# A change to a kernel

A Trainium2 kernel in raw Bass. Each change is traced through the code before it is run; then its result is given, and at the end why.

## The inputs

The reference program's inputs, by name, type and shape:

~~~text
x: float32 [16, 100, 512]
ctx_2048: float32 [16, 361, 512]
mask_1xSxS2_ff0: float32 [1, 100, 361]
L0_attn_w_q: float32 [512, 512]
L0_attn_w_k: float32 [512, 512]
L0_attn_w_v: float32 [512, 512]
L0_attn_w_o: float32 [512, 512]
L0_xattn_Wq: float32 [512, 2048]
L0_xattn_bq: float32 [2048]
L0_xattn_Wk: float32 [512, 512]
L0_xattn_bk: float32 [512]
L0_xattn_Wv: float32 [512, 512]
L0_xattn_bv: float32 [512]
L0_xattn_Wo: float32 [2048, 512]
L0_xattn_qn_w: float32 [128]
L0_xattn_kn_w: float32 [128]
L0_ffn_router_w: float32 [512, 8]
L0_ffn_router_b: float32 [8]
L0_ffn_expert_w: float32 [8, 512, 512]
L0_ffn_expert_b: float32 [8, 512]
L0_ffn_proj_w: float32 [512, 512]
L0_ffn_proj_b: float32 [512]
L0_ffn_norm_w: float32 [512]
~~~

## The kernel

This version passes the check below. Parts that the changes do not touch are left out, as marked.

~~~python
from contextlib import ExitStack
import concourse.bass as bass
from concourse import mybir
F32 = mybir.dt.float32
F32R = mybir.dt.float32r
U32 = mybir.dt.uint32
BF16 = mybir.dt.bfloat16
I32 = mybir.dt.int32
ALU = mybir.AluOpType
ACT = mybir.ActivationFunctionType
AX = mybir.AxisListType
P = 128
B, S, D = 16, 100, 512
DC = D // P
# ... lines 15 to 19 left out
XH, XKV, XHD = 16, 4, 128
XG = XH // XKV
SE = 361
KC, KT = 3, 121
SEP = KC * KT
SEQ = SE + 1
# ... lines 26 to 31 stand in the diff
def wait(eng, sem, value):
    if not isinstance(value, int) or value > 0:
        eng.wait_ge(sem, value)
def product3(eng, out, lhi, llo, rhi, rlo, terms, first=True, last=True):
# ... lines 36 to 38 left out
    for c in terms:
        for l, r in ((lhi, rhi), (lhi, rlo), (llo, rhi)):
            mm = eng.matmul(out, lhsT=l(c), rhs=r(c), start=first and k == 0, stop=last and k == n - 1)
            k += 1
    return mm
def self_attention_phase(nc, sem, x_nat, xT, w_q, w_k, w_v, w_o, Wq, bq, qn_w, kn_w, causal, ident, x1_d, q_d):
    with ExitStack() as ctx:
        def sb(name, shape, dt=F32):
            return ctx.enter_context(nc.sbuf_tensor(name, shape, dt))
# ... lines 48 to 57 left out
        stage = sb("a_stage", [P, 2, DC, D])
# ... lines 59 to 79 left out
        junk = sb("a_junk", [S, XG * XHD])
# ... lines 81 to 83 left out
        bank = [ctx.enter_context(nc.psum_tensor(f"a_bank{k}", [P, 512], F32)) for k in range(8)]
        s_bank = bank[0:SR]
        consts, w_raw, w_hi, w_lo = sem("a_consts"), [sem("a_w_raw0"), sem("a_w_raw1")], sem("a_w_hi"), sem("a_w_lo")
# ... lines 87 to 93 left out
        pt_done, pt_ev, v_done, v_ev = sem("pt_done"), sem("pt_ev"), sem("v_done"), sem("v_ev")
# ... lines 95 to 101 left out
        pieces = [(w_v, wvh[:], wvl[:]), (w_o, woh[:], wol[:])]
# ... lines 103 to 257 left out
        def _(act):
            def split_hi(n):
                act.wait_ge(w_raw[n % 2], 16 * (n // 2 + 1))
                act.activation(pieces[n][1], stage[:, n % 2], ACT.Copy).then_inc(w_hi, 1)
# ... lines 262 to 322 left out
        def _(dve):
            def split_lo(n):
                dve.wait_ge(w_hi, n + 1)
                dve.tensor_tensor(pieces[n][2], stage[:, n % 2], pieces[n][1].bitcast(F32),
                                  ALU.subtract).then_inc(w_lo, 1)
# ... lines 328 to 369 left out
            def body(i, par, pair):
# ... lines 371 to 413 left out
                if front:
                    dve.wait_ge(oT_hi, i + 1)
                    dve.tensor_tensor(oTl[:].rearrange("p c t -> p (c t)"), bank[7][:, 0:DC * S],
                                      oTh[:].bitcast(F32).rearrange("p c t -> p (c t)"),
                                      ALU.subtract).then_inc(oT_lo, 1)
# ... lines 419 to 421 left out
                if front:
# ... lines 423 to 430 left out
                    wait(dve, x1_out, 16 * i)
# ... lines 432 to 444 left out
        def _(pool):
# ... lines 446 to 452 left out
            def body(i, par, pair):
# ... lines 454 to 471 left out
                if front:
                    pool.wait_ge(mv_set, i + 1)
                    pool.tensor_tensor(rstd[:], mv[:, 1:2], ln_eps_s[0:S, :], ALU.add).then_inc(rstd_set, 1)
# ... lines 475 to 484 stand in the diff
        bv_s = sb("b_bv", [P, XKV])
        half_s = sb("b_half", [P, XG])
        rms_eps_s = sb("b_rms_eps", [P, XG])
# ... lines 488 to 503 stand in the diff
        pTh, pTl = sb("b_pTh", [KT, KC, XG * S], F32R), sb("b_pTl", [KT, KC, XG * S], F32R)
        oTh, oTl = sb("b_oTh", [P, XKV, XG * S], F32R), sb("b_oTl", [P, XKV, XG * S], F32R)
        x1_s, y_s = sb("b_x1", [S, D]), sb("b_y", [S, D])
        stat, mv, rstd = sb("b_stat", [S, 6]), sb("b_mv", [S, 2]), sb("b_rstd", [S, 1])
        bank = [ctx.enter_context(nc.psum_tensor(f"b_bank{k}", [P, 512], F32)) for k in range(8)]
        s_bank, t_bank, o_bank, kv_bank, y_bank = bank[0:2], bank[2:4], bank[4], bank[5:7], bank[7]
        consts, set_up = sem("b_consts"), sem("b_set_up")
        w_raw, w_hi, w_lo = [sem("b_w_raw0"), sem("b_w_raw1")], sem("b_w_hi"), sem("b_w_lo")
# ... lines 512 to 515 left out
        o_done, o_hi, o_lo = sem("b_o_done"), sem("b_o_hi"), sem("b_o_lo")
        v_done, v_hi, v_lo = sem("b_v_done"), sem("b_v_hi"), sem("b_v_lo")
        k_done, k_ev, k_ss, k_rs, k_rdy = sem("k_done"), sem("k_ev"), sem("k_ss"), sem("k_rs"), sem("k_rdy")
        kt_done, kt_hi, kt_lo = sem("kt_done"), sem("kt_hi"), sem("kt_lo")
        y_done, ysum, stat_set, mv_set = sem("b_y_done"), sem("b_ysum"), sem("b_stat_set"), sem("b_mv_set")
        rstd_set, x2_rdy, x1_in, x2_out = sem("b_rstd_set"), sem("x2_rdy"), sem("x1_in"), sem("x2_out")
# ... lines 522 to 527 stand in the diff
        logits_s, rank_s, cst = router_logits(stage), router_ranks(stage), route_consts(stage)
        pieces = []
        for w, h, l, n in ((Wk, Wkh, Wkl, DC), (Wv, Wvh, Wvl, DC), (Wo, Woh, Wol, XH)):
            pieces += [(w[:, c:c + 2], h[:, c:c + 2], l[:, c:c + 2]) for c in range(0, n, 2)]
# ... lines 532 to 554 left out
        def _(sp):
            def load_ctx(jn, c):
                if c == 0:
                    wait(sp, ctx_lo, 3 * jn)
                if c == 2:
                    sp.wait_ge(ctx_lo, 3 * jn + 1)
                src = ctxT[bass.ds(KC * jn + c, 1)].rearrange("a p c t -> p (a c) t")
                sp.dma_start(ctxr[:, c % 2], src).then_inc(ctx_in[c % 2], 16)
            def load_q(n, slot, free):
                wait(sp, s_done, free)
                src = q_d[bass.ds(n, 1)].rearrange("a p h t -> p (a h) t")
                sp.dma_start(q_s[:, slot].bitcast(F32), src).then_inc(q_in[slot], 16)
            def load_weights(n):
                if n >= 2:
                    sp.wait_ge(w_lo, n - 1)
                sp.dma_start(stage[:, n % 2], pieces[n][0]).then_inc(w_raw[n % 2], 16)
# ... lines 571 to 573 left out
            sp.dma_start(bk_s[:], bk.partition_broadcast(KT)).then_inc(consts, 16)
            sp.dma_start(ident_s[:], ident).then_inc(consts, 16)
            load_ctx(0, 1)
            load_q(0, 0, 0)
            sp.dma_start(mask_s[:], mask).then_inc(consts, 16)
            sp.dma_start(bv_s[:], bv).then_inc(consts, 16)
# ... lines 580 to 582 left out
            def body(j, par):
                first, last, past = kinds(j)
                if not past:
# ... lines 586 to 589 left out
                    if not last:
# ... lines 591 to 593 left out
                    if first:
                        load_weights(KV_PIECES + 2)
# ... lines 596 to 601 stand in the diff
                        load_weights(KV_PIECES + 5)
                    wait(sp, ysum, j)
                    sp.dma_start(x1_s[:], x1_d[bass.ds(j, 1)].rearrange("a t d -> t (a d)")).then_inc(x1_in, 16)
                if not past and not last:
                    load_q(4 * j + 4, 0, 16 * j + 12)
                if not first:
                    sp.wait_ge(x2_rdy, j)
                    sp.dma_start(x2_d[bass.ds(j - 1, 1)].rearrange("a t d -> t (a d)"), y_s[:]).then_inc(x2_out, 16)
                if first:
                    load_weights(KV_PIECES + 6)
                    load_weights(KV_PIECES + 7)
                    sp.wait_ge(w_lo, len(pieces))
                    sp.dma_start(rw_s, router_w).then_inc(router_in, 16)
                    sp.dma_start(rb_s, router_b.partition_broadcast(S)).then_inc(router_in, 16)
                    sp.dma_start(cst, route_c).then_inc(router_in, 16)
            over_batches(sp, body)
        @block.tensor
        def _(pe):
            def scores(j, s, h, par):
# ... lines 621 to 624 left out
                wait(pe, t_rdy, 16 * j + 4 * s + h - 1)
# ... lines 626 to 629 left out
            def transpose_probs(n, s, c):
                if c == 0:
                    pe.wait_ge(p_rdy, 4 * n + 4)
                    wait(pe, pt_lo, 3 * n)
# ... lines 634 to 639 left out
            def values_product(n, kv, j):
# ... lines 641 to 643 left out
                wait(pe, o_lo, n)
                cols = slice(kv * XHD, (kv + 1) * XHD)
                product3(pe, o_bank[:, 0:XG * S], lambda c: Vh[:, c, cols], lambda c: Vl[:, c, cols],
                         lambda c: pTh[:, c, :], lambda c: pTl[:, c, :], range(KC)).then_inc(o_done, 1)
            def values(j, c):
                if c == 2 and not (isinstance(j, int) and j == 0):
                    pe.wait_ge(v_lo, 3 * j + 1)
                product3(pe, value_bank(j, c)[0:KT, :], lambda i: ctxh[:, c, i, :], lambda i: ctxl[:, c, i, :],
                         lambda i: Wvh[:, i, :], lambda i: Wvl[:, i, :], range(DC)).then_inc(v_done, 1)
            def keys(jn, c, chunks=range(DC)):
                if chunks[0] == 0:
                    pe.wait_ge(ctx_lo, 3 * jn + c + 1)
                    if c < 2:
                        wait(pe, v_lo, 3 * (jn - 1) + c + 2)
# ... lines 658 to 672 left out
            def output(j, kv, heads=range(XG)):
                if heads[0] == 0:
                    pe.wait_ge(o_lo, 4 * j + kv + 1)
                if kv == 0 and heads[0] == 0:
                    wait(pe, ysum, j)
                mm = product3(pe, y_bank[0:S, :], lambda h: oTh[:, kv, h * S:(h + 1) * S],
                              lambda h: oTl[:, kv, h * S:(h + 1) * S], lambda h: Woh[:, XG * kv + h, :],
                              lambda h: Wol[:, XG * kv + h, :], heads, first=kv == 0 and heads[0] == 0,
                              last=kv == XKV - 1 and heads[-1] == XG - 1)
# ... lines 682 to 704 left out
            def body(j, par):
                first, last, past = kinds(j)
                for s in range(1 if past else 4):
# ... lines 708 to 733 left out
                    if s >= 2 and first:
                        pe.wait_ge(w_lo, KV_PIECES + 2 * (s - 1))
# ... lines 736 to 755 left out
                elif first:
                    pe.wait_ge(w_lo, len(pieces))
            over_batches(pe, body)
        @block.scalar
        def _(act):
            def split_hi(n):
                act.wait_ge(w_raw[n % 2], 16 * (n // 2 + 1))
                act.activation(pieces[n][1], stage[:, n % 2], ACT.Copy).then_inc(w_hi, 1)
            def keys_hi(jn, c, par):
                act.wait_ge(kt_done, 3 * jn + c + 1)
                act.activation(kTh[:, par, :, c * KT:(c + 1) * KT],
                               kv_bank[KEY_T_BANK[c]][:, 0:XKV * KT].rearrange("d (k t) -> d k t", k=XKV),
                               ACT.Copy).then_inc(kt_hi, 1)
            def values_hi(j, c):
                act.wait_ge(v_done, 3 * j + c + 1)
                act.activation(Vh[:, c, :], value_bank(j, c)[0:KT, :], ACT.Copy).then_inc(v_hi, 1)
            def probs_hi(n, c):
                act.wait_ge(pt_done, 3 * n + c + 1)
                act.activation(pTh[:, c, :], t_bank[c % 2][0:KT, 0:XG * S], ACT.Copy).then_inc(pt_hi, 1)
# ... lines 775 to 779 left out
            def x2_transposed(b):
                act.wait_ge(rt_done, b + 1)
                wait(act, lg_done, b)
# ... lines 783 to 788 stand in the diff
            for c in range(KC):
                values_hi(0, c)
                keys_hi(0, c, 0)
            def body(j, par):
                first, last, past = kinds(j)
                for s in range(1 if past else 4):
# ... lines 795 to 803 left out
                        exponent(j, s, 3)
# ... lines 805 to 810 stand in the diff
                        act.activation(oTh[:, kv, :], o_bank[:, 0:XG * S], ACT.Identity,
                                       bias=bv_s[:, kv:kv + 1]).then_inc(o_hi, 1)
                    if s == 0 and now and not first:
                        for c in range(KC):
                            values_hi(j, c)
                    if s in (2, 3) and not last:
                        keys_hi(j + 1, s - 2, 1 - par)
                    if s == 3 and not last:
# ... lines 819 to 823 left out
        def _(dve):
            def split_lo(n):
                dve.wait_ge(w_hi, n + 1)
                dve.tensor_tensor(pieces[n][2], stage[:, n % 2], pieces[n][1].bitcast(F32),
                                  ALU.subtract).then_inc(w_lo, 1)
            def key_squares(jn, c):
# ... lines 830 to 832 left out
                dve.tensor_tensor(kn[:, c % 2, :], key_bank(jn, c)[0:KT, :], bk_s[:], ALU.add).then_inc(k_ev, 1)
                wait(dve, k_ss, 3 * jn + c)
# ... lines 835 to 846 left out
            def keys_lo(jn, c, par):
                dve.wait_ge(kt_hi, 3 * jn + c + 1)
                cols = slice(c * KT, (c + 1) * KT)
                dve.tensor_tensor(kTl[:, par, :, cols],
                                  kv_bank[KEY_T_BANK[c]][:, 0:XKV * KT].rearrange("d (k t) -> d k t", k=XKV),
                                  kTh[:, par, :, cols].bitcast(F32), ALU.subtract).then_inc(kt_lo, 1)
            def values_lo(j, c):
                dve.wait_ge(v_hi, 3 * j + c + 1)
                dve.tensor_tensor(Vl[:, c, :], value_bank(j, c)[0:KT, :], Vh[:, c, :].bitcast(F32),
                                  ALU.subtract).then_inc(v_lo, 1)
            def probs_lo(n, c):
                dve.wait_ge(pt_hi, 3 * n + c + 1)
                dve.tensor_tensor(pTl[:, c, :], t_bank[c % 2][0:KT, 0:XG * S], pTh[:, c, :].bitcast(F32),
                                  ALU.subtract).then_inc(pt_lo, 1)
# ... lines 861 to 870 left out
            dve.memset(rms_eps_s[:], XHD * RMS_EPS).then_inc(set_up, 1)
            dve.memset(ln_eps_s[:], LN_EPS).then_inc(set_up, 1)
            dve.memset(probs[:, :, :, SE:SEP], 0.0).then_inc(set_up, 1)
# ... lines 874 to 890 left out
            def body(j, par):
                first, last, past = kinds(j)
                for s in range(1 if past else 4):
# ... lines 894 to 924 left out
                    if before:
                        kv = (s + 3) % 4
                        dve.wait_ge(o_hi, n)
                        dve.scalar_tensor_tensor(out=oTl[:, kv, :], in0=o_bank[:, 0:XG * S], scalar=bv_s[:, kv:kv + 1],
                                                 in1=oTh[:, kv, :].bitcast(F32), op0=ALU.add,
                                                 op1=ALU.subtract).then_inc(o_lo, 1)
# ... lines 931 to 933 left out
                    if s == 3 and not last:
                        keys_lo(j + 1, 1, 1 - par)
                        keys_lo(j + 1, 2, 1 - par)
# ... lines 937 to 949 stand in the diff
                    add_up(late, B - 1, B, 4)
# ... lines 951 to 958 left out
            def add_up(tmp, b0, b1, before):
# ... lines 960 to 967 left out
                dve.tensor_reduce(rank_s[:, b0:b1], above, AX.X, ALU.add).then_inc(rank_set, 1)
# ... lines 969 to 984 left out
            def apply_norm(j):
                dve.wait_ge(rstd_set, 2 * (j + 1))
                dve.tensor_scalar(y_s[:], y_s[:], mv[:, 0:1], rstd[:, 0:1], ALU.subtract,
                                  ALU.mult).then_inc(x2_rdy, 1)
            over_batches(dve, body)
        @block.gpsimd
        def _(pool):
            def carry_wait(k):
                pool.tensor_tensor(pcarry[:, k:k + 1], half_s[:, 0:1], half_s[:, 0:1], ALU.add)
            def split_ctx(jn, c):
                pool.wait_ge(ctx_in[c % 2], ctx_loads(jn, c))
                wait(pool, v_done, 3 * (jn - 1) + c + 1)
                carry_wait(c)
                pool.tensor_scalar(ctxh[:, c], ctxr[:, c % 2], 1.0, 1.0, ALU.mult, ALU.mult).then_inc(ctx_hi, 1)
                pool.wait_ge(ctx_hi, 3 * jn + c + 1)
                pool.tensor_tensor(ctxl[:, c], ctxr[:, c % 2], ctxh[:, c].bitcast(F32),
                                   ALU.subtract).then_inc(ctx_lo, 1)
            def key_rsqrt(jn, c):
                k = 3 * jn + c
                pool.wait_ge(k_ss, k + 1)
                pool.tensor_tensor(krs[:, c, :], kss[:, c, :], rms_eps_s[0:KT, :], ALU.add).then_inc(k_rs, 1)
                pool.wait_ge(k_rs, 2 * k + 1)
                pool.tensor_tensor(krs[:, c, :], krs[:, c, :], half_s[0:KT, :], ALU.pow).then_inc(k_rs, 1)
# ... lines 1008 to 1018 left out
            for c in range(KC):
                key_rsqrt(0, c)
            def body(j, par):
                first, last, past = kinds(j)
                if not past:
                    normalise(j, 0)
                    if not last:
                        split_ctx(j + 1, 0)
                        split_ctx(j + 1, 1)
                    normalise(j, 1)
                    if not last:
# ... lines 1030 to 1035 stand in the diff
                    pool.wait_ge(mv_set, j)
                    pool.tensor_tensor(rstd[:], mv[:, 1:2], ln_eps_s[0:S, :], ALU.add).then_inc(rstd_set, 1)
                    pool.wait_ge(rstd_set, 2 * j - 1)
                    pool.tensor_tensor(rstd[:], rstd[:], half_s[0:S, 0:1], ALU.pow).then_inc(rstd_set, 1)
                if not past:
# ... lines 1041 to 1048 stand in the diff
    return stage[0:S, 1, 0, P:P + B * E].rearrange("p (b e) -> p b e", e=E)
def route_consts(stage):
    return stage[:, 1, 1, 0:ROUTE_COLS]
def route_const(stage, k):
    return route_consts(stage)[0:S, ROUTE_SPANS[k][0]:ROUTE_SPANS[k][1]]
def feed_forward_phase(nc, sem, stage, rank_set, x2_out, x2_d, y_d, pick_d, expert_w, expert_b, proj_w, proj_b, norm_w,
                       ident, out):
    x2_f = x2_d.rearrange("b s d -> (b s) d")
    out_f = out.rearrange("b s d -> (b s) d")
# ... lines 1058 to 1063 stand in the diff
        half_s = small[:, 0:1]
        ss, rr, rstd = [[small[:, 4 + k * NT + t:5 + k * NT + t] for t in range(NT)] for k in range(3)]
        mv = [small[:, 4 + 3 * NT + 2 * t:6 + 3 * NT + 2 * t] for t in range(NT)]
        shift = [small[:, 4 + 5 * NT + t:5 + 5 * NT + t] for t in range(NT)]
        stat = sb("c_stat", [P, NT, 6])
        nw_s, pb_s, ones_s = stage[:, 0, 0], stage[0:1, 0, 1], stage[:, 1, 0, 0:P]
        x2a = sb("c_x2a", [P, 3, D])
        xg = sb("c_xg", [P, 3, D])
        tok_s, tok_f = sb("c_tok", [P, NJ], U32), sb("c_tok_f", [P, NJ])
        pick_b, pick_s = sb("c_pick_b", [S, B, 4], U32), sb("c_pick", [P, NT, 4], U32)
        te_s, te_f = sb("c_te", [1, NJ], I32), sb("c_te_f", [1, NJ])
        logit, rank = router_logits(stage), router_ranks(stage)
        with ExitStack() as early:
            def rt(name, shape):
                return early.enter_context(nc.sbuf_tensor(name, shape, F32))
# ... lines 1079 to 1087 left out
        eb_s = sb("c_eb", [P, E, D])
        with nc.sbuf_tensor("c_cmp", [S, 2 * B, NT - 1], F32) as cmp_s, nc.sbuf_tensor("c_te_cmp", [1, NJ, E], F32) as te_cmp, \
                nc.sbuf_tensor("c_ntile", [S, E, NT], F32) as ntile:
            pass
        xgh, xgl = sb("c_xgh", [P, 2, DC, P], F32R), sb("c_xgl", [P, 2, DC, P], F32R)
        with nc.sbuf_tensor("c_Z", [S, 2 * B, 2, NJ], BF16) as Zs, nc.sbuf_tensor("c_by_pick", [S, 3, 2, B, E], F32) as by_pick:
            pass
        h_s, y_s = sb("c_h", [P, 2, D]), sb("c_y", [P, 2, D])
        with nc.sbuf_tensor("c_Q", [S, 2 * B, P], BF16) as Qs, nc.sbuf_tensor("c_Zone", [S, 2 * B, NJ], BF16) as Zone:
            pass
# ... lines 1098 to 1117 stand in the diff
        x2_in, eb_in = [sem(f"c_x2_in{k}") for k in range(5)], sem("c_eb_in")
        ident_in, set_up, pick_out, pick_in = sem("c_ident_in"), sem("c_set_up"), sem("c_pick_out"), sem("c_pick_in")
        w_raw, w_hi, w_lo = [sem(f"c_w_raw{k}") for k in range(18)], sem("c_w_hi"), [sem("c_w_lo_pool"), sem("c_w_lo_dve")]
# ... lines 1121 to 1125 left out
        r_in, r_w1, c_rdy = [sem(f"c_r_in{k}") for k in range(NT)], sem("c_r_w1"), sem("c_c_rdy")
        ct_done, c_hi, c_lo, p_done = sem("c_ct_done"), sem("c_c_hi"), sem("c_c_lo"), sem("c_p_done")
        tail_in, pb_split = sem("c_tail_in"), sem("c_pb_split")
# ... lines 1129 to 1139 stand in the diff
        def weight_of(t, k):
            return pick_s[0:rows(t), t, 2 + k:3 + k].bitcast(F32)
        def x2_tile(t):
            return x2a[0:rows(t), t] if t < 3 else x2b[0:rows(t), t - 3]
# ... lines 1144 to 1155 stand in the diff
            sp.wait_ge(pick_rdy, 2)
            sp.dma_start(pick_d.rearrange("(b s) c -> s b c", s=S), pick_b[:]).then_inc(pick_out, 16)
            sp.dma_start(pb_s, proj_b.rearrange("(a d) -> a d", a=1)).then_inc(tail_in, 16)
            sp.dma_start(nw_s, norm_w.partition_broadcast(P)).then_inc(tail_in, 16)
            sp.dma_start(x2a[:], x2_f[0:3 * P, :].rearrange("(t p) d -> p t d", p=P)).then_inc(x2_in[0], 16)
            sp.wait_ge(pick_out, 16)
            full = (NT - 1) * P
            sp.dma_start(pick_s[:, 0:NT - 1], pick_d[0:full, :].rearrange("(t p) c -> p t c", p=P)).then_inc(pick_in, 16)
            sp.dma_start(pick_s[0:rows(NT - 1), NT - 1], pick_d[full:B * S, :]).then_inc(pick_in, 16)
            for j in range(NJ):
                sp.wait_ge(y_rdy, j + 1)
                sp.dma_start(y_d[j * P:(j + 1) * P, :], y_s[:, j % 2]).then_inc(y_out[j % 2], 16)
            sp.wait_ge(r_w1, 1)
            for k in range(3):
                sp.dma_start(x2b[:, 3 * k:3 * k + 3], x2_f[(3 + 3 * k) * P:(6 + 3 * k) * P, :].rearrange("(t p) d -> p t d", p=P)).then_inc(x2_in[k + 1], 16)
            sp.dma_start(x2b[0:rows(NT - 1), NT - 4], x2_f[(NT - 1) * P:B * S, :]).then_inc(x2_in[4], 16)
            for t in range(NT):
                sp.wait_ge(o_rdy, t + 1)
                sp.dma_start(out_f[t * P:t * P + rows(t), :], u_s[0:rows(t), t]).then_inc(out_in, 16)
            sp.wait_ge(out_in, 16 * NT)
        @block.tensor
        def _(pe):
# ... lines 1178 to 1199 left out
            for j in range(NJ):
                e = e_next
                if j + 1 < NJ:
# ... lines 1203 to 1211 stand in the diff
                    w = [Ehl[:, bass.ds(e, 1), k, c, :].rearrange("p a d -> p (a d)") for k in range(2)]
                    pe.matmul(h_bank[j % 2][:], lhsT=xgh[:, j % 2, c, :], rhs=w[0], start=c == 0, stop=False)
# ... lines 1214 to 1216 left out
            def transpose_combined(t):
                pe.wait_ge(c_rdy, t + 1)
                n = rows(t)
                for c in range(DC):
                    mm = pe.transpose(t_bank[t % 2][:, c * P:c * P + n], r_s[0:n, 0, t, c * P:(c + 1) * P], ident_s[0:n, 0:n])
# ... lines 1222 to 1228 stand in the diff
                    transpose_combined(t + 1)
                pe.wait_ge(c_lo, t + 1)
                wait(pe, u_rdy, t - 1)
                n = rows(t)
                product3(pe, p_bank[t % 2][0:n, :], lambda c: cTh[:, t % 2, c, 0:n], lambda c: cTl[:, t % 2, c, 0:n],
                         lambda c: Phl[:, 0, c, :], lambda c: Phl[:, 1, c, :], range(DC), last=False)
# ... lines 1235 to 1237 left out
        def _(act):
            def split_hi(n):
                act.wait_ge(w_raw[n], 16)
                act.activation(pieces[n][2], pieces[n][1], ACT.Copy).then_inc(w_hi, 1)
# ... lines 1242 to 1248 stand in the diff
                wait(act, h_done, j - 1)
                act.activation(xgh[:, j % 2].rearrange("p c t -> p (c t)"), t_bank[j % 2][:], ACT.Copy).then_inc(g_hi, 1)
            slots_hi(0)
            for j in range(NJ):
                if j + 1 < NJ:
                    slots_hi(j + 1)
# ... lines 1255 to 1263 stand in the diff
                    act.wait_ge(tail_in, 32)
                    act.activation(ones_r[:], ones_s[0:1, :], ACT.Copy).then_inc(pb_split, 1)
                    act.activation(pbh[:], pb_s, ACT.Copy).then_inc(pb_split, 1)
            def weigh_first(t):
                n = rows(t)
                act.wait_ge(r_in[t], 32)
                act.activation(r_s[0:n, 0, t], r_s[0:n, 0, t], ACT.Copy, scale=weight_of(t, 0)).then_inc(r_w1, 1)
            def combined_hi(t):
                n = rows(t)
                act.wait_ge(ct_done, t + 1)
                wait(act, p_done, t - 1)
                act.activation(cTh[:, t % 2, :, 0:n], t_bank[t % 2][:].rearrange("p (c t) -> p c t", c=DC)[:, :, 0:n],
                               ACT.Copy).then_inc(c_hi, 1)
            def square(t):
                n = rows(t)
                act.wait_ge(u_rdy, t + 1)
                act.activation(junk[0:n, t % 2], u_s[0:n, t], ACT.Square, accum_out=ss[t][0:n, :]).then_inc(sq_done, 1)
            def layer_norm(t):
                n = rows(t)
                act.wait_ge(shift_set, t + 1)
                act.activation(u_s[0:n, t], u_s[0:n, t], ACT.Identity, scale=rstd[t][0:n, :], bias=shift[t][0:n, :]).then_inc(o_rdy, 1)
# ... lines 1285 to 1295 left out
        def _(dve):
# ... lines 1297 to 1300 left out
            dve.wait_ge(rank_set, 2)
# ... lines 1302 to 1305 left out
            dve.tensor_tensor(chosen[:, 1], picked[:], chosen[:, 0], ALU.subtract).then_inc(route, 1)
            dve.wait_ge(route, 3)
            dve.tensor_tensor(dlogit[:], logit, over_experts(lmax[:]), ALU.subtract).then_inc(route, 1)
# ... lines 1309 to 1316 left out
            count = run[0][:, 8 + B - 1]
# ... lines 1318 to 1337 left out
            dve.tensor_tensor(cmp_s[:], q12.unsqueeze(2).to_broadcast([S, 2 * B, NT - 1]),
                              thr_s[:, 1:NT].unsqueeze(1).to_broadcast([S, 2 * B, NT - 1]), ALU.is_ge).then_inc(route, 1)
# ... lines 1340 to 1363 left out
            dve.wait_ge(route, 30)
# ... lines 1365 to 1378 stand in the diff
            dve.tensor_reduce(wsum[:], weight[:], AX.X, ALU.add).then_inc(route, 1)
# ... lines 1380 to 1389 left out
                                     op1=ALU.add).then_inc(pick_rdy, 1)
# ... lines 1391 to 1402 stand in the diff
                dve.wait_ge(h_done, j + 1)
                wait(dve, y_rdy, j - 1)
                dve.tensor_tensor(h_s[:, j % 2], h_bank[j % 2][:], eb_s[:, bass.ds(e, 1), :].rearrange("p a d -> p (a d)"),
                                  ALU.add).then_inc(h_rdy, 1)
            def combine(t):
                n = rows(t)
                dve.wait_ge(r_w1, t + 1)
                dve.scalar_tensor_tensor(out=r_s[0:n, 0, t], in0=r_s[0:n, 1, t], scalar=weight_of(t, 1), in1=r_s[0:n, 0, t],
                                         op0=ALU.mult, op1=ALU.add).then_inc(c_rdy, 1)
            def combined_lo(t):
                n = rows(t)
                dve.wait_ge(c_hi, t + 1)
                dve.tensor_tensor(cTl[:, t % 2, :, 0:n], t_bank[t % 2][:].rearrange("p (c t) -> p c t", c=DC)[:, :, 0:n],
                                  cTh[:, t % 2, :, 0:n].bitcast(F32), ALU.subtract).then_inc(c_lo, 1)
            def residual(t):
# ... lines 1418 to 1421 left out
                dve.tensor_tensor(u_s[0:n, t], p_bank[t % 2][0:n, :], x2_tile(t), ALU.add).then_inc(u_rdy, 1)
            def mean_square(t):
                n = rows(t)
                dve.wait_ge(sq_done, t + 1)
                dve.tensor_scalar(rr[t][0:n, :], ss[t][0:n, :], D * RMS_EPS, None, ALU.add).then_inc(ms_set, 1)
# ... lines 1427 to 1447 left out
            dve.tensor_tensor(pbl[:], pb_s, pbh[:].bitcast(F32), ALU.subtract).then_inc(pb_split, 1)
            dve.tensor_scalar(nw_s, nw_s, float(D) ** 0.5, None, ALU.mult).then_inc(pb_split, 1)
            dve.wait_ge(pb_split, 4)
            combine(0)
            for t in range(NT + 3):
                if t + 1 < NT:
                    combine(t + 1)
                if t < NT:
                    combined_lo(t)
                if 2 <= t <= NT + 1:
                    mean_square(t - 2)
                if 1 <= t <= NT:
# ... lines 1460 to 1462 left out
                if 2 <= t <= NT + 1:
                    rms_norm(t - 2)
# ... lines 1465 to 1471 stand in the diff
                pool.indirect_dma_start(out=xg[:, j % 3], out_offset=None, in_=x2_f,
# ... lines 1473 to 1478 left out
            pool.wait_ge(x2_out, 16 * B)
# ... lines 1480 to 1487 stand in the diff
                n = rows(t)
                for k in range(2):
                    pool.indirect_dma_start(out=r_s[0:n, k, t], out_offset=None, in_=y_d,
# ... lines 1491 to 1513 left out
def build(nc, args, out):
    x1_d = nc.dram_tensor("x1_d", (B, S, D), F32, kind="Internal").ap()
    x2_d = nc.dram_tensor("x2_d", (B, S, D), F32, kind="Internal").ap()
    y_d = nc.dram_tensor("y_d", (NJ * P, D), F32, kind="Internal").ap()
    pick_d = nc.dram_tensor("pick_d", (B * S, 4), U32, kind="Internal").ap()
    q_d = nc.dram_tensor("q_d", (B * XKV, P, 2, XG * S), F32, kind="Internal").ap()
    first = []
    def early_sem(name):
        first.append(nc.alloc_semaphore(name=name))
        return first[-1]
    with ExitStack() as ctx:
        def sem(name):
            return ctx.enter_context(nc.semaphore(name))
        a = args
        stage = ctx.enter_context(nc.sbuf_tensor("stage", [P, 2, 2, D], F32))
        self_attention_phase(nc, early_sem, a["x"], a["xT"], a["w_q"], a["w_k"], a["w_v"], a["w_o"], a["Wq"], a["bq"],
                             a["qn_w"], a["kn_w"], a["causal"], a["ident"], x1_d, q_d)
# ... lines 1531 to 1537 stand in the diff
                           a["proj_b"], a["norm_w"], a["ident"], out)
def layouts(inputs):
    import numpy as np
    def chunks(w):
        return w.reshape(w.shape[0] // P, P, w.shape[1]).transpose(1, 0, 2)
    a = {k: np.asarray(v) for k, v in inputs.items()}
    x, context = a["x"], a["ctx_2048"]
    padded = np.zeros((B, SEP, D), context.dtype)
    padded[:, :SE] = context
    token = np.arange(B)[None, :] * S + np.arange(P)[:, None]
    route_c = np.concatenate([
# ... lines 1549 to 1595 left out
~~~

## The check

Each version is built for the chip and then run in the instruction-level simulator with its race detector on. The run must end, and the outputs must be finite and agree with the reference within bounds. A version can fail by a data race, a semaphore race, a deadlock, NaN or inf, wrong values, a read of memory that it has not written, or a refusal by the build. The simulator fills memory that was never written with NaN and refuses most reads of bytes that still belong to an earlier tile. The race detector takes semaphore waits and drains, with what follows from them, as order. Queue order serves between TensorE's matmuls and transposes, except in the row-tile case below; on another engine it does not order a compute instruction's write after an earlier compute instruction's read, whatever the distance. It also counts as data races, when nothing orders them, two engines on one PSUM bank and 32-partition quadrant, reads included; two matmuls from different row tiles of one tiling mode into one bank and quadrant; and two Pool instructions in which different Q7 cores both read or both write the same 16 partitions, the cores being counted from each operand's start partition. A wait on an engine's compute instruction covers its earlier compute instructions. Most reads of SBUF or PSUM bytes last written under another tensor's name are refused, padding included.

## Change 1, to the kernel above

~~~diff
--- before.py
+++ after.py
@@ -26,6 +26,7 @@
 E = 8
 NT = 13
 NJ = 32
+PRE = 3
 ROUTE_WIDTHS = (S, P, NJ, E * E, NT, B)
 ROUTE_COLS = sum(ROUTE_WIDTHS)
 ROUTE_SPANS = [(sum(ROUTE_WIDTHS[:k]), sum(ROUTE_WIDTHS[:k + 1])) for k in range(len(ROUTE_WIDTHS))]
@@ -475,10 +476,17 @@
                     pool.wait_ge(rstd_set, 2 * i + 1)
                     pool.tensor_tensor(rstd[:], rstd[:], half_s[0:S, 0:1], ALU.pow).then_inc(rstd_set, 1)
             over_batches(pool, body)
-def cross_attention_phase(nc, sem, stage, ctxT, Wk, Wv, Wo, bk, bv, mask, ident, router_w, router_b, route_c, x1_d, q_d, x2_d):
+def cross_attention_phase(nc, sem, stage, ctxT, Wk, Wv, Wo, bk, bv, mask, ident, router_w, router_b, route_c, expert_w, x1_d, q_d, x2_d):
     with ExitStack() as ctx:
         def sb(name, shape, dt=F32):
             return ctx.enter_context(nc.sbuf_tensor(name, shape, dt))
+        first_pieces = expert_alias(nc, expert_w, PRE, "b")
+        Wkh, Wkl = sb("b_Wkh", [P, DC, D], F32R), sb("b_Wkl", [P, DC, D], F32R)
+        Wvh, Wvl = sb("b_Wvh", [P, DC, D], F32R), sb("b_Wvl", [P, DC, D], F32R)
+        ctxr = sb("b_ctxr", [P, 2, DC, KT])
+        ctxh, ctxl = sb("b_ctxh", [P, KC, DC, KT], F32R), sb("b_ctxl", [P, KC, DC, KT], F32R)
+        junk = sb("b_junk", [KT, XKV * XHD])
+        kn = sb("b_kn", [KT, 2, XKV * XHD])
         ident_s = sb("b_ident", [P, P])
         mask_s = sb("b_mask", [S, SE])
         bk_s = sb("b_bk", [KT, XKV * XHD])
@@ -488,16 +496,15 @@
         ln_eps_s = sb("b_ln_eps", [P, 1])
         carry = sb("b_carry", [S, XG + 1])
         pcarry = sb("b_pcarry", [P, 16])
-        Wkh, Wkl = sb("b_Wkh", [P, DC, D], F32R), sb("b_Wkl", [P, DC, D], F32R)
-        Wvh, Wvl = sb("b_Wvh", [P, DC, D], F32R), sb("b_Wvl", [P, DC, D], F32R)
         Woh, Wol = sb("b_Woh", [P, XH, D], F32R), sb("b_Wol", [P, XH, D], F32R)
         q_s = sb("b_q", [P, 2, 2, XG * S], F32R)
-        ctxr = sb("b_ctxr", [P, 2, DC, KT])
-        ctxh, ctxl = sb("b_ctxh", [P, KC, DC, KT], F32R), sb("b_ctxl", [P, KC, DC, KT], F32R)
-        kn = sb("b_kn", [KT, 2, XKV * XHD])
-        junk = sb("b_junk", [KT, XKV * XHD])
         kss, krs = sb("b_kss", [KT, KC, XKV]), sb("b_krs", [KT, KC, XKV])
-        kTh, kTl = sb("b_kTh", [P, 2, XKV, SEP + 1], F32R), sb("b_kTl", [P, 2, XKV, SEP + 1], F32R)
+        with nc.sbuf_tensor("b_equal", [S, (B - 1) * E * E], F32) as equal_s:
+            pass
+        kTh = sb("b_kTh", [P, 2, XKV, SEP + 1], F32R)
+        with nc.sbuf_tensor("b_above", [S, (B - 1) * E * E], F32) as above_s:
+            pass
+        kTl = sb("b_kTl", [P, 2, XKV, SEP + 1], F32R)
         Vh, Vl = sb("b_Vh", [KT, KC, XKV * XHD], F32R), sb("b_Vl", [KT, KC, XKV * XHD], F32R)
         probs = sb("b_probs", [S, 2, XG, SEP])
         nmax, psums, rinv = sb("b_nmax", [S, 2, XG]), sb("b_psums", [S, 2, XG]), sb("b_rinv", [S, 2, XG])
@@ -522,6 +529,7 @@
         router_in, rt_done, rt_ev, lg_done, lg_ev = [sem(f"b_{k}") for k in ("router_in", "rt_done", "rt_ev", "lg_done", "lg_ev")]
         rk, rank_set = sem("b_rk"), sem("b_rank_set")
         tri_s = route_const(stage, 3)
+        e_raw, e_hi, e_lo = [sem(f"b_e_raw{n}") for n in range(2 * PRE)], sem("b_e_hi"), sem("b_e_lo")
         rw_s = stage[:, 0, 0, 0:DC * E].rearrange("p (c e) -> p c e", e=E)
         rb_s = stage[0:S, 0, 0, DC * E:(DC + 1) * E]
         x2T = stage[:, 0, 1, 0:DC * S]
@@ -596,6 +604,11 @@
                         load_weights(KV_PIECES + 3)
                     if not last:
                         load_ctx(j + 1, 2)
+                    if last:
+                        sp.wait_ge(v_done, KC * B)
+                        for n in range(2 * PRE):
+                            raw = first_pieces[n][1].rearrange("p (c d) -> p c d", c=2)
+                            sp.dma_start(raw, first_pieces[n][0]).then_inc(e_raw[n], 16)
                     load_q(4 * j + 3, 1, 16 * j + 8)
                     if first:
                         load_weights(KV_PIECES + 4)
@@ -783,6 +796,9 @@
                 if isinstance(b, int) and b == 0:
                     act.wait_ge(w_lo, len(pieces))
                 act.activation(x2T, kv_bank[0][:, 0:DC * S], ACT.Copy).then_inc(rt_ev, 1)
+            def expert_hi(n):
+                act.wait_ge(e_raw[n], 16)
+                act.activation(first_pieces[n][2], first_pieces[n][1], ACT.Copy).then_inc(e_hi, 1)
             for n in range(KV_PIECES):
                 split_hi(n)
             act.wait_ge(consts, 64)
@@ -805,6 +821,9 @@
                     if first:
                         for k in range(2):
                             split_hi(KV_PIECES + 2 * s + k)
+                    if last and s >= 2:
+                        for n in range(PRE * (s - 2), PRE * (s - 1)):
+                            expert_hi(n)
                     if before:
                         kv = (s + 3) % 4
                         act.wait_ge(o_done, n)
@@ -937,13 +956,12 @@
                     if s == 3 and not first:
                         dve.wait_ge(x2_out, 16 * j)
                 if past:
-                    early = [a.rearrange(f)[0:S, 0:(B - 1) * E * E] for a, f in
-                             ((ctxr[:], "p k c t -> p (k c t)"), (kn[:], "t k d -> t (k d)"))]
-                    late = [junk[0:S, k * E * E:(k + 1) * E * E] for k in range(2)]
+                    early = [equal_s[:], above_s[:]]
+                    late = [kn[0:S, 0, k * E * E:(k + 1) * E * E] for k in range(2)]
                     compare(early, 0, B - 1)
                     residual_norm(j - 1)
+                    apply_norm(j - 1)
                     add_up(early, 0, B - 1, 0)
-                    apply_norm(j - 1)
                     keep_logits(B - 1)
                     dve.wait_ge(lg_ev, B)
                     compare(late, B - 1, B)
@@ -1030,6 +1048,9 @@
                         key_rsqrt(j + 1, 0)
                         split_ctx(j + 1, 2)
                     normalise(j, 2)
+                    if last:
+                        expert_lo(0)
+                        expert_lo(1)
                     if not last:
                         key_rsqrt(j + 1, 1)
                 if not first:
@@ -1041,8 +1062,28 @@
                     if not last:
                         key_rsqrt(j + 1, 2)
                     normalise(j, 3)
+                    if last:
+                        for n in range(2, 2 * PRE):
+                            expert_lo(n)
+            def expert_lo(n):
+                pool.wait_ge(e_hi, n + 1)
+                pool.tensor_tensor(first_pieces[n][3], first_pieces[n][1], first_pieces[n][2].bitcast(F32),
+                                   ALU.subtract).then_inc(e_lo, 1)
             over_batches(pool, body)
     return rank_set, x2_out
+def expert_alias(nc, expert_w, count, phase):
+    pieces = []
+    with ExitStack() as raw:
+        low = []
+        for e in range(count):
+            raw.enter_context(nc.sbuf_tensor(f"{phase}_Eskip{e}", [P, DC, D], F32))
+            low.append(raw.enter_context(nc.sbuf_tensor(f"{phase}_Eraw{e}", [P, DC, D], F32)))
+    with nc.sbuf_tensor(f"{phase}_Esplit", [P, count, 2, DC, D], F32R) as Ehl:
+        pass
+    return [split_piece(expert_w[e], low[e], Ehl[:, e], k) for e in range(count) for k in range(2)]
+def split_piece(src, raw, hl, k):
+    half = slice(2 * k, 2 * k + 2)
+    return [src[:, half]] + [a[:, half].rearrange("p c d -> p (c d)") for a in (raw, hl[:, 0], hl[:, 1])]
 def router_logits(stage):
     return stage[0:S, 1, 1, D - B * E:D].rearrange("p (b e) -> p b e", e=E)
 def router_ranks(stage):
@@ -1058,6 +1099,16 @@
     with ExitStack() as ctx:
         def sb(name, shape, dt=F32):
             return ctx.enter_context(nc.sbuf_tensor(name, shape, dt))
+        with ExitStack() as tail:
+            def tl(name, shape, dt=F32):
+                return tail.enter_context(nc.sbuf_tensor(name, shape, dt))
+            r_s = tl("c_r", [P, 2, NT, D])
+            x2b = tl("c_x2b", [P, NT - 3, D])
+            u_s = tl("c_u", [P, NT, D])
+            junk = tl("c_junk", [P, 2, D])
+            cTh, cTl = tl("c_cTh", [P, 2, DC, P], F32R), tl("c_cTl", [P, 2, DC, P], F32R)
+        pieces = expert_alias(nc, expert_w, E, "c")
+        Ehl = sb("c_Ehl", [P, E, 2, DC, D], F32R)
         ident_s = sb("c_ident", [P, P])
         below_s, iota_s, slot_s, tri_s, thr_s, tokid_s = [route_const(stage, k) for k in range(len(ROUTE_SPANS))]
         small = sb("c_small", [P, 7 * NT + 4])
@@ -1098,20 +1149,6 @@
         with nc.sbuf_tensor("c_Pskip", [P, DC, D], F32), nc.sbuf_tensor("c_Praw", [P, DC, D], F32) as Praw:
             pass
         Phl = sb("c_Phl", [P, 2, DC, D], F32R)
-        with ExitStack() as tail:
-            def tl(name, shape, dt=F32):
-                return tail.enter_context(nc.sbuf_tensor(name, shape, dt))
-            r_s = tl("c_r", [P, 2, NT, D])
-            x2b = tl("c_x2b", [P, NT - 3, D])
-            u_s = tl("c_u", [P, NT, D])
-            junk = tl("c_junk", [P, 2, D])
-            cTh, cTl = tl("c_cTh", [P, 2, DC, P], F32R), tl("c_cTl", [P, 2, DC, P], F32R)
-        with ExitStack() as raw:
-            Eraw = []
-            for e in range(E):
-                raw.enter_context(nc.sbuf_tensor(f"c_Eskip{e}", [P, DC, D], F32))
-                Eraw.append(raw.enter_context(nc.sbuf_tensor(f"c_Eraw{e}", [P, DC, D], F32)))
-        Ehl = sb("c_Ehl", [P, E, 2, DC, D], F32R)
         bank = [ctx.enter_context(nc.psum_tensor(f"c_bank{k}", [P, 512], F32)) for k in range(8)]
         t_bank, h_bank, p_bank = bank[0:2], bank[2:4], bank[2:4]
         in_bank, all_bank, tok_bank = bank[5:8]
@@ -1129,11 +1166,7 @@
         ms_set, var_set, shift_set = sem("c_ms_set"), sem("c_var_set"), sem("c_shift_set")
         u_rdy, sq_done, rr_set, norm_step = sem("c_u_rdy"), sem("c_sq_done"), sem("c_rr_set"), sem("c_norm_step")
         mv_set, rstd_set, o_rdy, out_in = sem("c_mv_set"), sem("c_rstd_set"), sem("c_o_rdy"), sem("c_out_in")
-        def piece(src, raw, hl, k):
-            half = slice(2 * k, 2 * k + 2)
-            return [src[:, half]] + [a[:, half].rearrange("p c d -> p (c d)") for a in (raw, hl[:, 0], hl[:, 1])]
-        pieces = [piece(expert_w[e], Eraw[e], Ehl[:, e], k) for e in range(E) for k in range(2)]
-        pieces += [piece(proj_w, Praw, Phl, k) for k in range(2)]
+        pieces += [split_piece(proj_w, Praw, Phl, k) for k in range(2)]
         NP = len(pieces)
         def rows(t):
             return P if t < NT - 1 else B * S - P * (NT - 1)
@@ -1144,12 +1177,12 @@
         block = ctx.enter_context(nc.Block())
         @block.sync
         def _(sp):
-            for n in range(NP):
-                if n == 4:
+            for n in range(2 * PRE, NP):
+                if n == 2 * PRE + 4:
                     sp.dma_start(ident_s[:], ident).then_inc(ident_in, 16)
                     sp.dma_start(eb_s[:], expert_b.partition_broadcast(P)).then_inc(eb_in, 16)
+                if n == 2 * E:
                     sp.wait_ge(xg_in[1], 16)
-                if n == 2 * E - 2:
                     sp.wait_ge(x2_out, 16 * B)
                 raw = pieces[n][1].rearrange("p (c d) -> p c d", c=2)
                 sp.dma_start(raw, pieces[n][0]).then_inc(w_raw[n], 16)
@@ -1203,9 +1236,9 @@
                     transpose_slots(j + 1)
                 pe.wait_ge(g_lo, j + 1)
                 wait(pe, h_rdy, j - 1)
-                if j < E:
-                    wait(pe, w_lo[0], j)
-                    pe.wait_ge(w_lo[1], j + 2)
+                if PRE <= j < E:
+                    pe.wait_ge(w_lo[0], j - PRE + 1)
+                    pe.wait_ge(w_lo[1], j - PRE + 1)
                 for c in range(DC):
                     if c == DC - 1 and j + 1 < NJ:
                         e_next = expert(j + 1)
@@ -1222,7 +1255,7 @@
                 mm.then_inc(ct_done, 1)
             pe.wait_ge(h_rdy, NJ)
             pe.wait_ge(pb_split, 3)
-            pe.wait_ge(w_lo[0], E + 1)
+            pe.wait_ge(w_lo[0], E - PRE + 2)
             transpose_combined(0)
             for t in range(NT):
                 if t + 1 < NT:
@@ -1242,7 +1275,7 @@
             act.activation(iota_b[:], iota_s, ACT.Copy).then_inc(iota_set, 1)
             act.wait_ge(route, 5)
             act.activation(elogit[:], dlogit[:], ACT.Exp).then_inc(exp_rdy, 1)
-            for n in range(4):
+            for n in range(2 * PRE, 2 * E):
                 split_hi(n)
             def slots_hi(j):
                 act.wait_ge(gt_done, j + 1)
@@ -1255,9 +1288,6 @@
                 act.wait_ge(h_rdy, j + 1)
                 wait(act, y_out[j % 2], 16 * (j // 2))
                 act.activation(y_s[:, j % 2], h_s[:, j % 2], ACT.Silu).then_inc(y_rdy, 1)
-                if 2 * j + 4 < 2 * E:
-                    split_hi(2 * j + 4)
-                    split_hi(2 * j + 5)
                 if j == E - 1:
                     split_hi(2 * E)
                     split_hi(2 * E + 1)
@@ -1365,14 +1395,13 @@
             dve.scalar_tensor_tensor(out=tok_s[:], in0=tok_f[:], scalar=float(S), in1=tok_bank[:, 0:NJ], op0=ALU.mult,
                                      op1=ALU.add).then_inc(tok_set, 1)
             def split_lo(n):
-                dve.wait_ge(w_hi, n + 1)
+                dve.wait_ge(w_hi, n + 1 - 2 * PRE)
                 dve.tensor_tensor(pieces[n][3], pieces[n][1], pieces[n][2].bitcast(F32), ALU.subtract).then_inc(w_lo[1], 1)
             def slots_lo(j):
                 dve.wait_ge(g_hi, j + 1)
                 dve.tensor_tensor(xgl[:, j % 2].rearrange("p c t -> p (c t)"), t_bank[j % 2][:],
                                   xgh[:, j % 2].bitcast(F32).rearrange("p c t -> p (c t)"), ALU.subtract).then_inc(g_lo, 1)
-            split_lo(0)
-            split_lo(1)
+            split_lo(2 * PRE + 1)
             dve.wait_ge(exp_rdy, 1)
             dve.tensor_tensor(weight[:], picked[:], elogit[:], ALU.mult).then_inc(route, 1)
             dve.wait_ge(route, 31)
@@ -1391,12 +1420,12 @@
             dve.wait_ge(route, 36)
             dve.tensor_copy(pick_b[:].bitcast(F32)[:, :, 2:4].rearrange("p b k -> p k b"),
                             w12.rearrange("p (k b) -> p k b", k=2)).then_inc(pick_rdy, 1)
-            split_lo(3)
+            split_lo(2 * PRE + 3)
             slots_lo(0)
             dve.wait_ge(eb_in, 16)
             for j in range(NJ):
-                if 1 <= j <= E - 2:
-                    split_lo(2 * j + 3)
+                if j < E - PRE - 2:
+                    split_lo(2 * (PRE + j) + 5)
                 if j + 1 < NJ:
                     slots_lo(j + 1)
                 e = dve.value_load(te_s[0:1, j:j + 1], min_val=0, max_val=E - 1)
@@ -1465,7 +1494,7 @@
         @block.gpsimd
         def _(pool):
             def split_lo(n):
-                pool.wait_ge(w_hi, n + 1)
+                pool.wait_ge(w_hi, n + 1 - 2 * PRE)
                 pool.tensor_tensor(pieces[n][3], pieces[n][1], pieces[n][2].bitcast(F32), ALU.subtract).then_inc(w_lo[0], 1)
             def gather_slots(j):
                 wait(pool, gt_done, j - 2)
@@ -1480,8 +1509,11 @@
             pool.wait_ge(tok_set, 1)
             for j in range(NJ):
                 gather_slots(j)
-                if 2 <= j <= E:
-                    split_lo(2 * (j - 1))
+                if j == 2:
+                    split_lo(2 * PRE)
+                    split_lo(2 * PRE + 2)
+                if PRE <= j < E - 2:
+                    split_lo(2 * j + 4)
                 if j in (E + 2, E + 3):
                     split_lo(2 * E + j - E - 2)
             def gather_results(t):
@@ -1531,7 +1563,7 @@
         numbers = sorted(handle.num for handle in first)
         nc.gpsimd.sem_clear(range(numbers[0], numbers[-1] + 1))
         rank_set, x2_out = cross_attention_phase(nc, sem, stage, a["ctxT"], a["Wk"], a["Wv"], a["Wo"], a["bk"], a["bv"],
-                                                  a["mask"], a["ident"], a["router_w"], a["router_b"], a["route_c"], x1_d, q_d, x2_d)
+                                                  a["mask"], a["ident"], a["router_w"], a["router_b"], a["route_c"], a["expert_w"], x1_d, q_d, x2_d)
         for handle in first:
             nc.release_semaphore(handle)
         feed_forward_phase(nc, sem, stage, rank_set, x2_out, x2_d, y_d, pick_d, a["expert_w"], a["expert_b"], a["proj_w"],
~~~

### Trace

1. The hunks in order.
   - `PRE = 3`.
   - Cross attention: gains `expert_w` and `first_pieces` (names `b_Eskip*`, `b_Eraw*`, `b_Esplit`). `Wk*`, `Wv*`, `ctxr`, `ctxh/l`, `junk`, `kn` move to the bottom. `b_equal` and `b_above` are laid under `kTh` and `kTl`.
   - New semaphores `e_raw[0..5]`, `e_hi`, `e_lo`.
   - SP: six weight loads in the last batch behind `v_done`. ACT: `expert_hi`. Pool: `expert_lo`.
   - DVE: `early` and `late` scratch replaced, `apply_norm` moved before `add_up`.
   - New functions `expert_alias` and `split_piece`.
   - Feed forward: `tail`, `expert_alias(..., "c")` and `c_Ehl` move to the front. SP starts at piece 6. ACT's splits start at piece `2 * PRE`, the `w_hi` counts of DVE and Pool are shifted by `2 * PRE`, and PE's `w_lo` counts change with `PRE`.
   - `build` passes `expert_w`.

2. Phase b addresses, in bytes per partition after `stage`. Three skip/raw pairs take 6 * 8192 = 49152, and `b_Esplit` takes 3 * 2 * 4 * 512 * 4 = 49152. Raw e lies at e * 16384 + 8192, exactly on `Ehl[:, e, 1]`. Above the same base: `Wk*` 0 to 16384, `Wv*` to 32768, `ctxr` 3872 to 36640, `ctxh/l` about 5824 each (5808 padded to 32) to 48288, `junk` to 50336, `kn` to 54432. The early weights thus cover Wk, Wv, all ctx buffers and the first 864 bytes of `junk`, but not `kn`.

3. Space in phase b. The rest: ident 512, mask 1472, bk 2048, small ones about 224, Wo 65536, q 6400, kss/krs 128, kT 23296, V 12288, probs 11616, three small 96, pT 9600, oT 12800, x1/y 4096, stats 96. From 54432 this reaches 204640, and with `stage` 8192 it is 212832. The Trainium skill's SBUF page gives 224 - 16, about 208 KiB. The new tensors are transient, so it fits, with padding to 32 assumed.

4. Is the raw load safe over its old readers? `sp.wait_ge(v_done, KC * B)` is 48, the last `values(15, 2)`. That covers PE's reads of Wv and ctx. Keys for batch 15 are split in body 14 (`keys_hi(j + 1, ...)` under `not last`), so their matmuls and Wk reads are earlier on PE. Pool's ctx work precedes through `pe.wait_ge(ctx_lo, ...)`. The DVE write of `junk` would precede through k_ss, k_rs and the key transpose; the squaring line itself is left out. No later `load_ctx` exists, since it is guarded by `not last`. On the printed lines this closes.

5. Can the waits lock? SP waits for v_done 48 before `load_q(63, ...)`. ACT takes `values_hi(15, c)` at s = 0, so PE makes those products before it needs q 63 at s = 3. ACT does pieces 0, 1, 2 at s = 2 and 3, 4, 5 at s = 3. Pool's `expert_lo(0)` and `(1)` need e_hi 1 and 2 after `normalise(15, 2)`, whose exponents ACT has already issued. Pool then does the rstd pair (29, 30), `normalise(15, 3)`, and `expert_lo(2..5)` with e_hi 3..6. All six values are reached and no cycle appears.

6. Operands of `expert_lo`: two SBUF float inputs and an in-place output with identical element order. All start at partition 0, so each Q7 core works on its own partitions. Raw is read as `b_Eraw`, which the DMA wrote, and high as `b_Esplit`, which ACT wrote. Both names agree.

7. DVE scratch. `early` takes 15 * 64 * 4 = 3840 bytes at the base of `kTh` and of `kTl`. One parity half is 4 * 364 * 4 = 5824, so only parity 0 is touched. Batch 15 uses parity 1, batch 14's reads are long past. `late` is `kn[0:S, 0, 0:128]`, at 50336 and up, clear of the early weights. Writes and reads use the same name.

8. `apply_norm(15)` waits rstd_set 32. Pool in the past body waits mv_set 16, raises 31, then 32. `residual_norm` is before it on DVE, and neither needs `add_up`. Closed.

9. Feed-forward counts. ACT splits 6..15 and then 16, 17, so w_hi ends at 12, and `n + 1 - 6` gives 1..12. Pool: 6, 8 at j = 2; 10, 12, 14 at j = 3, 4, 5; 16, 17 at j = 10, 11: seven, and PE waits E - PRE + 2 = 7. DVE: 7, 9, then 11, 13, 15 at j = 0, 1, 2: five. PE at j = 3 asks 1 and 1, at j = 7 asks 5 and 5. The counts agree.

10. Is the carry between phases ordered? `e_lo` is never waited on, and PE has no weight wait for j < 3. Order rests on the end of phase b's block, which is not printed. The passing SP also wrote piece 0 in phase c at once, without a wait, so that end evidently orders engines. Possible doubt, not a certain fault.

11. SP in phase c: ident and expert bias are issued at n = 10, with `xg_in` and `x2_out` waits at n = 16, before Praw. Pieces 6..15 lie at 49152 to 131072, while b's `y_s`, still read by the last x2 store, is at 202496. No overlap there. The exact places of Praw and the routing tensors depend on omitted lines.

12. Who writes the bytes that PE reads as weights, and under which name? PE reads `w = [Ehl[:, bass.ds(e, 1), k, c, :]...]`, and `Ehl = sb("c_Ehl", ...)`. Experts 0..2 were written in phase b through `hl[:, 0]` and `hl[:, 1]` of `nc.sbuf_tensor(f"{phase}_Esplit", ...)`, that is `b_Esplit`. Same base and layout, so the values would be right, but the last writer's name is `b_Esplit`.

13. Does anything rewrite them under `c_Ehl`? Phase c's `pieces = expert_alias(nc, expert_w, E, "c")` yields views of `c_Eraw*` and `c_Esplit`. ACT writes `pieces[n][2]`, and DVE and Pool write `pieces[n][3]`, all `c_Esplit`. The removed local `piece(...)` had used `Ehl[:, e]` itself, so writer and reader shared a name. Now no printed line writes through `c_Ehl`. The check refuses most reads of bytes last written under another tensor's name, so experts 3..7 would be refused as well.

14. When is it met? At j = 0, after g_lo 1, the first expert matmul reads `rhs=w[0]` from `c_Ehl` whichever expert `te_s` names. It is met on every schedule. By contrast `Phl` is still passed directly to `split_piece`, so the projection keeps its name.

15. Weighing. Space, waits, counts and phase b overlaps close on what is printed. The unwaited `e_lo` is only a possible race and depends on the block's end. The certain fault is the name mismatch: weights written under `b_Esplit` and `c_Esplit` are read under `c_Ehl`. The forecast is a refused read of another tensor's bytes at the first expert matmul.

Verdict before the run: it reads memory that it has not written, or goes out of bounds (chance of passing: 12 in 100).

### Result

The version failed with a data race.

~~~text
PsumBankConflict: PSUM bank conflict (core 0): Activation READ(b_bank4) and the earlier PE WRITE(b_bank4) both use PSUM bank 4, partitions 0-31, and nothing orders them: the earlier instruction is PE instruction #6742 and engine Activation is only synchronized with PE instructions through #6721.
Prior Instruction I-5134 :  PE Matmult out=[dt.float32@b_bank4_set:[[512, 128], [1, 400]]] in=[dt.float32r@b_pTh_set+800:[[1200, 121], [1, 400]], dt.float32r@b_Vl_set+1152:[[1536, 121], [1, 128]]] start_tensor_calc=False stop_tensor_calc=True tile_size=(128, 128) tile_position=(0, 0)  update:S[b_o_done]++1
Current Instruction I-5935 : ACT Activation wait:S[b_o_done]>=2 out=[dt.float32r@b_oTh_set+400:[[1600, 128], [1, 400]]] in=[dt.float32@b_bank4_set:[[512, 128], [1, 400]], dt.float32@b_bv_set+1:[[4, 128], [1, 1]], 1, 0] func=ActivationFunctionType.Identity  update:S[b_o_hi]++1
~~~

## Why change 1 failed

Another version passed the same check. Against the failing version (the hunks that bear on the fault; 5 others are left out):

~~~diff
--- before.py
+++ after.py
@@ -822,8 +822,8 @@
                         for k in range(2):
                             split_hi(KV_PIECES + 2 * s + k)
                     if last and s >= 2:
-                        for n in range(PRE * (s - 2), PRE * (s - 1)):
-                            expert_hi(n)
+                        for m in range(PRE * (s - 2), PRE * (s - 1)):
+                            expert_hi(m)
                     if before:
                         kv = (s + 3) % 4
                         act.wait_ge(o_done, n)
~~~

The cause is a reused Python name. In ACT's body the added loop `for n in range(PRE * (s - 2), PRE * (s - 1)):` stands just before `if before:` and `act.wait_ge(o_done, n)`. At s = 2 it runs over 0, 1, 2 and leaves n = 2.

In the last batch, j = 15, the wait should name the product count, likely 4 * 15 + 2 = 62. The build emitted `wait:S[b_o_done]>=2`, long since met. The offsets confirm the place: `b_oTh_set+400` and `b_bv_set+1` are kv = (2 + 3) % 4 = 1. ACT may therefore read `o_bank` while PE is still writing it (PE #6742, with ACT ordered only through #6721). At s = 3 the wait would be 5 instead of 63 (not run).

The rule comes from the check and the message: two engines on one PSUM bank and quadrant need an order. The Trainium skill's PSUM page agrees and reports an error and wrong data on a collision. A chip can be harmed: nothing orders the pair, so ACT can also copy an unfinished or older product.

Renaming the variable to `m` in `for m in range(...)` and `expert_hi(m)` leaves n alone. The wait gets its count back, which is a cure.

The trace in hindsight. Step 5 went wrong. It said "ACT does pieces 0, 1, 2 at s = 2 and 3, 4, 5 at s = 3" and counted e_hi, but never followed the loop variable into the next printed lines, `kv = (s + 3) % 4` and `act.wait_ge(o_done, n)`. It assumed those neighbours unchanged. One look shows n = 2 after the loop where a count near 62 is needed. Its search for locks could not see this, since a wait that is too small never blocks.

Steps 12 to 15 found a separate mismatch: weights written as `b_Esplit` and `c_Esplit`, read as `c_Ehl`. Under the stated naming rule it would likely be refused, but this run stopped earlier, and the printed hunks do not show whether the passing version still has it. Steps 14 and 15 ranked it first, although the bank conflict comes a whole phase earlier. Step 15's claim that the waits close on what is printed is false, since the wait on `o_done` is printed and gets the wrong count. Step 10 argued the end of the phase from what the passing code did, which is a hint and no proof; the step rightly left it as a doubt. The sums of steps 2, 3 and 9 recount correctly.

To carry over. When a loop is inserted into an unrolled kernel body, check whether its variable is already a wait count there, and evaluate every later wait in that body with the value the loop leaves behind.
